# A change to a kernel

A Trainium2 kernel in raw Bass. Each change is traced through the code before it is run; then its result is given, and at the end why.

## The inputs

From the reference program:

~~~python
kernel_name = 'mk_dlrm_tower_d1_rec_r8_499f8b'
~~~

The reference program's inputs, by name, type and shape:

~~~text
dense_ctx: float32 [1024, 16]
ids: int32 [1024, 39]
tbl_0: float32 [12500, 16]
tbl_1: float32 [125000, 16]
tbl_2: float32 [12500, 16]
tbl_3: float32 [125000, 16]
tbl_4: float32 [125000, 16]
tbl_5: float32 [1000, 16]
tbl_6: float32 [1250, 16]
tbl_7: float32 [12500, 16]
tbl_8: float32 [125000, 16]
tbl_9: float32 [12500, 16]
tbl_10: float32 [125000, 16]
tbl_11: float32 [1250, 16]
tbl_12: float32 [1250, 16]
tbl_13: float32 [1250, 16]
tbl_14: float32 [1000, 16]
tbl_15: float32 [125000, 16]
tbl_16: float32 [1000, 16]
tbl_17: float32 [125000, 16]
tbl_18: float32 [12500, 16]
tbl_19: float32 [125000, 16]
tbl_20: float32 [12500, 16]
tbl_21: float32 [125000, 16]
tbl_22: float32 [12500, 16]
tbl_23: float32 [1000, 16]
tbl_24: float32 [125000, 16]
tbl_25: float32 [125000, 16]
tbl_26: float32 [125000, 16]
tbl_27: float32 [125000, 16]
tbl_28: float32 [125000, 16]
tbl_29: float32 [12500, 16]
tbl_30: float32 [1250, 16]
tbl_31: float32 [12500, 16]
tbl_32: float32 [12500, 16]
tbl_33: float32 [12500, 16]
tbl_34: float32 [1250, 16]
tbl_35: float32 [12500, 16]
tbl_36: float32 [1250, 16]
tbl_37: float32 [12500, 16]
tbl_38: float32 [1250, 16]
W_top1: float32 [400, 512]
b_top1: float32 [512]
W_top2: float32 [512, 256]
b_top2: float32 [256]
W_top3: float32 [256, 1]
L0_rec_f0: float32 [1521, 128]
L0_rec_f1: float32 [4992, 128]
L0_rec_f2: float32 [4992, 128]
~~~

## The kernel

This version passes the check below.

~~~python
import concourse.bass as bass
from concourse import mybir
from contextlib import ExitStack
class Linear:
    def __init__(self, register, times, plus):
        self.register, self.times, self.plus = register, times, plus
    def __add__(self, k):
        return Linear(self.register, self.times, self.plus + k)
    def __sub__(self, k):
        return self + -k
    def __mul__(self, k):
        return Linear(self.register, self.times * k, self.plus * k)
    __radd__, __rmul__ = __add__, __mul__
def value(x):
    return x if isinstance(x, int) else x.register * x.times + x.plus
def build_cin_tower(nc, dense_ctx, ids, tables, W_top1, b_top1, W_top2, b_top2, W_top3, f0, f1, f2, out):
    fp32 = mybir.dt.float32
    fp32r = mybir.dt.float32r
    ALU = mybir.AluOpType
    ACT = mybir.ActivationFunctionType
    AX = mybir.AxisListType
    AP = bass.AP
    B, F = ids.shape
    D = tables[0].shape[1]
    M = f0.shape[1]
    P = 128
    CHUNKS = B // P
    GRP = 4
    DB = D // GRP
    N = P // GRP * D
    GROUPS = CHUNKS * GRP
    KK = 3
    SHIFTS = (F + 1) // 2
    T1 = -(-SHIFTS // KK)
    R1 = F * KK
    PARTS = ((0, 1), (1, 4), (4, T1))
    BF = 4
    BLOCKS = -(-F // BF)
    BY_ACT = (0, 3, 5, 8)
    BY_DVE = tuple(b for b in range(BLOCKS) if b not in BY_ACT)
    YBANKS = 5
    J = P // D
    U = P // J
    UG = U // GRP
    FB = F + 1
    H1, H2 = W_top1.shape[1], W_top2.shape[1]
    M1, M2 = H1 // P, H2 // P
    DC = dense_ctx.shape[1]
    LASTC = CHUNKS - 1
    GB = UG * BLOCKS
    ACTS = len(BY_ACT)
    SUMS = F - BF * ACTS
    JOINS = 5
    L1_PROD, L1_HIGH, L1_LOW, L1_MULTIPLY = ([4 * t + at for t in range(T1)] for at in (0, 2, 3, 8))
    X1_HIGH, X1_LOW = 33, 34
    LAG, TR_LAG = 1, 1
    CONTRACT_AT = ((2, 8, 14, 20), (56, 62, 68, 74), (82, 88, 94, 100), (122, 128, 134, 140))
    X0R_SECOND_AT, X0T_AT, X0R_FIRST_AT = 11, (86, 92, 98, 104), 150
    L3_FIELDS = 4
    L3_AT = tuple(26 + 2 * i for i in range(-(-F // L3_FIELDS)))
    TOP1_AT, TOP2_AT, TOP3_AT = (50, 51, 53, 54), (61, 63), 70
    DIAG_AT = ((22, 25, 28, 31), (75, 76, 77, 79), (101, 102, 104, 105), (142, 144, 147, 149))
    STORE_AT = (106, 107, 109, 111)
    GATHERS_FROM = 10
    PER_UNIT = 3
    x0_twice = nc.dram_tensor("x0_twice", [CHUNKS, GRP, 2 * F, N], fp32).ap()
    f0_fg = nc.dram_tensor("f0_fg", [F, 2 * F, M], fp32).ap()
    f0_gf = nc.dram_tensor("f0_gf", [F, 2 * F, M], fp32).ap()
    with ExitStack() as ctx:
        def sb(name, shape, dt=fp32):
            return ctx.enter_context(nc.sbuf_tensor(name, shape, dt))
        def ps(name, shape):
            return ctx.enter_context(nc.psum_tensor(name, shape, fp32))
        def sem(name):
            return ctx.enter_context(nc.semaphore(name))
        w1_high = sb("w1_high", [R1, T1, M], fp32r)
        w1_low = sb("w1_low", [R1, T1, M], fp32r)
        w2_high = sb("w2_high", [P, F, M], fp32r)
        w2_low = sb("w2_low", [P, F, M], fp32r)
        w3 = sb("w3", [P, F, M])
        wt1 = sb("wt1", [P, 3, H1])
        wt1_dense = sb("wt1_dense", [DC, H1])
        wt2 = sb("wt2", [P, M1, H2])
        wt3 = sb("wt3", [P, M2])
        bt1 = sb("bt1", [P, M1])
        bt2 = sb("bt2", [P, M2])
        ident = sb("ident", [P, P])
        own_sample = sb("own_sample", [P, J])
        own_shift = sb("own_shift", [R1, KK])
        keep = sb("keep", [R1, KK])
        ids_sb = sb("ids_sb", [P, F], mybir.dt.int32)
        emb = sb("emb", [P, F, D])
        dense_T = sb("dense_T", [DC, B])
        x0T = sb("x0T", [F, D * P])
        pair_a = sb("pair_a", [R1, N])
        pair_b = sb("pair_b", [R1, T1, N])
        prod = sb("prod", [R1, 2, N])
        prod_high = sb("prod_high", [R1, 2, N], fp32r)
        prod_low = sb("prod_low", [R1, 2, N], fp32r)
        x1_high = sb("x1_high", [P, 2, N], fp32r)
        x1_low = sb("x1_low", [P, 2, N], fp32r)
        scaled_y = sb("scaled_y", [P, 2, ACTS, BF, P])
        sum_y = sb("sum_y", [P, 2, BF, P])
        r1_part = sb("r1_part", [P, U, J])
        r1 = sb("r1", [P, P])
        x2T = sb("x2T", [P, 2, UG, P])
        x0R = sb("x0R", [P, U, FB])
        x0_diag = sb("x0_diag", [P, UG, J, FB])
        cross = sb("cross", [P, P, FB])
        r3 = sb("r3", [P, P])
        h1 = sb("h1", [P, M1, P])
        h2 = sb("h2", [P, M2, P])
        y_sb = sb("y_sb", [1, P])
        scaled_flat = scaled_y[:].rearrange("p a b c n -> p (a b c n)")
        f0_sb = scaled_flat[0:R1, 0:T1 * M].rearrange("p (c m) -> p c m", m=M)
        f0T_sb = scaled_flat[0:R1, T1 * M:2 * T1 * M].rearrange("p (c m) -> p c m", m=M)
        f1_sb = cross[:].rearrange("p b f -> p (b f)")[:, 0:F * M].rearrange("p (f m) -> p f m", m=M)
        dense_sb = x2T[:, 0, 0, :].rearrange("p (c k) -> p c k", k=DC)
        p_x1 = ps("p_x1", [P, N])
        p_y = [ps(f"p_y_{i}", [P, BF * P]) for i in range(YBANKS)]
        p_cross = ps("p_cross", [P, N])
        p_top = ps("p_top", [P, N])
        filter1_copied = sem("filter1_copied")
        filter1_in = sem("filter1_in")
        filter2_in = sem("filter2_in")
        filter3_in = sem("filter3_in")
        top_in = sem("top_in")
        dense_in = sem("dense_in")
        ids_in = sem("ids_in")
        gathered = sem("gathered")
        ident_ready = sem("ident_ready")
        setup_done = sem("setup_done")
        ones_set = sem("ones_set")
        x0_stored = [sem(f"x0_stored_{g}") for g in range(GRP)]
        pair_a_in = sem("pair_a_in")
        pair_b_in = [sem(f"pair_b_in_{i}") for i in range(len(PARTS))]
        weights_high = sem("weights_high")
        weights_split = sem("weights_split")
        prod_ready = sem("prod_ready")
        high_ready = sem("high_ready")
        low_ready = sem("low_ready")
        prod_used = sem("prod_used")
        x1_high_ready = sem("x1_high_ready")
        x1_low_ready = sem("x1_low_ready")
        y_ready = sem("y_ready")
        scaled = sem("scaled")
        summed = sem("summed")
        joined = sem("joined")
        parts_ready = sem("parts_ready")
        r1_ready = sem("r1_ready")
        tr_ready = sem("tr_ready")
        tr_evac = sem("tr_evac")
        diag_ready = sem("diag_ready")
        cross_summed = sem("cross_summed")
        cross_ready = sem("cross_ready")
        top_summed = sem("top_summed")
        top_evac = sem("top_evac")
        out_stored = sem("out_stored")
        def is_last(c, g):
            return isinstance(c, int) and c == LASTC and g == GRP - 1
        def group(c, g):
            return GRP * c + g
        def unit(c, g, u):
            return U * c + UG * g + u
        def after(c, g):
            return (c, g + 1) if g + 1 < GRP else (c + 1, 0)
        def before(c, g):
            return (c, g - 1) if g else (c - 1, GRP - 1)
        def place(x, ring):
            if isinstance(x, int):
                return x % ring
            assert x.times % ring == 0
            return x.plus % ring
        def x0T_bank(c, k):
            return p_y[k] if isinstance(c, int) and c == 0 else p_top
        def tr_x0T(c, k):
            return 6 * c + k
        def tr_x0R(c, k):
            return 6 * c + GRP + k
        def top_use(c, k):
            return 2 + 4 * c + k
        def wait(eng, semaphore, count):
            if not (isinstance(count, int) and count <= 0):
                eng.wait_ge(semaphore, value(count))
        def worked_out(eng, count):
            return count if isinstance(count, int) else eng.snap(eng.to_reg(value(count)))
        def chunks(eng, body, end):
            body(0)
            with eng.Fori(0, LASTC - 2) as before_c:
                body(Linear(before_c, 1, 1))
            body(LASTC - 1)
            body(LASTC)
            if end:
                end()
        def has_second_next(c):
            return isinstance(c, Linear) or c + 2 < CHUNKS
        block = ctx.enter_context(nc.Block())
        @block.sync
        def _(sp):
            sp.dma_start(ids_sb[:], ids[0:P, :]).then_inc(ids_in, 16)
            sp.dma_start(f0_fg[:, 0:F, :], f0.rearrange("(f g) m -> f g m", g=F)).then_inc(filter1_copied, 16)
            sp.dma_start(f0_fg[:, F:2 * F, :], f0.rearrange("(f g) m -> f g m", g=F)).then_inc(filter1_copied, 16)
            sp.dma_start(f0_gf[:, 0:F, :], f0.rearrange("(f g) m -> g f m", g=F)).then_inc(filter1_copied, 16)
            sp.dma_start(f0_gf[:, F:2 * F, :], f0.rearrange("(f g) m -> g f m", g=F)).then_inc(filter1_copied, 16)
            sp.dma_start(dense_sb, dense_ctx.rearrange("(c p) k -> p c k", p=P)).then_inc(dense_in, 16)
            sp.dma_start(f1_sb, f1.rearrange("(f g) m -> g f m", g=P)).then_inc(filter2_in, 16)
            sp.wait_ge(filter1_copied, 64)
            for dst, src in ((f0_sb, f0_fg), (f0T_sb, f0_gf)):
                sp.dma_start(dst, AP(tensor=src.tensor, offset=0,
                                     ap=[[(2 * F + 1) * M, F], [T1 * M, KK], [1, T1 * M]])).then_inc(filter1_in, 16)
            sp.dma_start(w3[:], AP(tensor=f2.tensor, offset=0,
                                   ap=[[M, P], [M * M, F], [1, M]])).then_inc(filter3_in, 16)
            sp.dma_start(wt1[:], W_top1[0:3 * P, :].rearrange("(k p) n -> p k n", p=P)).then_inc(top_in, 16)
            sp.dma_start(wt1_dense[:], W_top1[3 * P:3 * P + DC, :]).then_inc(top_in, 16)
            sp.dma_start(wt2[:], W_top2.rearrange("(k p) n -> p k n", p=P)).then_inc(top_in, 16)
            sp.dma_start(wt3[:], W_top3.rearrange("(k p) n -> p (k n)", p=P),
                         allow_slow_non_contiguous=True).then_inc(top_in, 16)
            sp.dma_start(bt1[:], b_top1.rearrange("(k p) -> p k", p=P),
                         allow_slow_non_contiguous=True).then_inc(top_in, 16)
            sp.dma_start(bt2[:], b_top2.rearrange("(k p) -> p k", p=P),
                         allow_slow_non_contiguous=True).then_inc(top_in, 16)
            def load_ids(c):
                sp.wait_ge(gathered, value(16 * F * c))
                sp.dma_start(ids_sb[:], AP(tensor=ids.tensor, offset=value(P * F * c),
                                           ap=[[F, P], [1, F]])).then_inc(ids_in, 16)
            def first_group(c, g):
                return isinstance(c, int) and c == 0 and g == 0
            def load_pair_b(c, g, part):
                lo, hi = PARTS[part]
                base = value((c * GRP + g) * (2 * F * N) + lo * N)
                stored = worked_out(sp, 16 * (c + 1))
                used = 0 if first_group(c, g) else worked_out(sp, T1 * group(*before(c, g)) + hi)
                sp.wait_ge(x0_stored[g], stored)
                if not first_group(c, g):
                    sp.wait_ge(prod_ready, used)
                sp.dma_start(pair_b[:, lo:hi, :].rearrange("p c n -> p (c n)"),
                             AP(tensor=x0_twice.tensor, offset=base,
                                ap=[[N, F], [T1 * N, KK], [1, (hi - lo) * N]])).then_inc(pair_b_in[part], 16)
            def load_pair_a(c, g):
                base = value((c * GRP + g) * (2 * F * N))
                stored = worked_out(sp, 16 * (c + 1))
                used = 0 if first_group(c, g) else worked_out(sp, T1 * group(c, g))
                sp.wait_ge(x0_stored[g], stored)
                if not first_group(c, g):
                    sp.wait_ge(prod_ready, used)
                sp.dma_start(pair_a[:], AP(tensor=x0_twice.tensor, offset=base,
                                           ap=[[N, F], [0, KK], [1, N]])).then_inc(pair_a_in, 16)
            def load_pairs(c, g):
                for part in range(len(PARTS) - 1):
                    load_pair_b(c, g, part)
                load_pair_a(c, g)
                load_pair_b(c, g, len(PARTS) - 1)
            load_ids(1)
            load_pair_a(0, 0)
            for part in range(len(PARTS)):
                load_pair_b(0, 0, part)
            load_pairs(0, 1)
            def body(c):
                for g in range(GRP):
                    if g == GRP - 1 and has_second_next(c):
                        load_ids(c + 2)
                    two_on = after(*after(c, g))
                    if not (isinstance(two_on[0], int) and two_on[0] >= CHUNKS):
                        load_pairs(*two_on)
            chunks(sp, body, None)
            sp.wait_ge(out_stored, 16 * CHUNKS)
        @block.gpsimd
        def _(pool):
            pool.memset(ident[:], 0.0).then_inc(ident_ready, 1)
            pool.wait_ge(ident_ready, 1)
            pool.affine_select(out=ident[:], in_=ident[:], compare_op=ALU.not_equal, fill=1.0, base=0,
                               pattern=[[-1, P]], channel_multiplier=1).then_inc(ident_ready, 1)
            def gather_waits(c):
                pool.wait_ge(ids_in, value(16 * (c + 1)))
                if not (isinstance(c, int) and c == 0):
                    pool.wait_ge(tr_ready, value(tr_x0T(c - 1, GRP - 1) + 1))
            def gather(fields):
                for f in fields:
                    pool.indirect_dma_start(emb[:, f, :], None, tables[f],
                                            bass.IndirectOffsetOnAxis(ap=ids_sb[:, f:f + 1], axis=0)
                                            ).then_inc(gathered, 16)
            def join(c, g, u):
                n = unit(c, g, u)
                blocks = scaled_y[:, u % 2]
                pool.wait_ge(scaled, value(ACTS * n + 3))
                pool.tensor_tensor(blocks[:, 1], blocks[:, 1], blocks[:, 2], ALU.add).then_inc(joined, 1)
                pool.wait_ge(scaled, value(ACTS * n + 4))
                pool.wait_ge(joined, value(JOINS * n + 1))
                pool.tensor_tensor(blocks[:, 1], blocks[:, 1], blocks[:, 3], ALU.add).then_inc(joined, 1)
                pool.wait_ge(summed, value(SUMS * (n + 1)))
                pool.wait_ge(joined, value(JOINS * n + 2))
                pool.tensor_tensor(blocks[:, 1], blocks[:, 1], sum_y[:, u % 2], ALU.add).then_inc(joined, 1)
                pool.wait_ge(joined, value(JOINS * n + 3))
                pool.tensor_tensor(blocks[:, 1, 0:2], blocks[:, 1, 0:2], blocks[:, 1, 2:4], ALU.add).then_inc(joined, 1)
                if UG * g + u == GATHERS_FROM and has_second_next(c):
                    gather_waits(c + 2)
                pool.wait_ge(joined, value(JOINS * n + 4))
                wait(pool, cross_summed, UG * (group(c, g) - 1))
                pool.tensor_tensor(x2T[:, g % 2, u, :], blocks[:, 1, 0, :], blocks[:, 1, 1, :],
                                   ALU.add).then_inc(joined, 1)
            gather_waits(0)
            gather(range(F))
            gather_waits(1)
            gather(range(PER_UNIT * (U - GATHERS_FROM)))
            def body(c):
                for i in range(U):
                    join(c, i // UG, i % UG)
                    if i >= GATHERS_FROM:
                        done, there = PER_UNIT * (i - GATHERS_FROM), has_second_next(c)
                    else:
                        done = PER_UNIT * (U - GATHERS_FROM + i)
                        there = not isinstance(c, int) or c < LASTC
                    if there:
                        gather(range(min(done, F), min(done + PER_UNIT, F)))
            chunks(pool, body, None)
        @block.vector
        def _(dve):
            dve.memset(x0R[:, :, F:FB], 1.0).then_inc(ones_set, 1)
            dve.wait_ge(ident_ready, 2)
            dve.reduce_sum(own_sample[:], ident[:].rearrange("p (d j) -> p j d", j=J), AX.X).then_inc(setup_done, 1)
            dve.reduce_sum(own_shift[:], ident[0:R1, 0:R1].rearrange("p (f k) -> p k f", k=KK),
                           AX.X).then_inc(setup_done, 1)
            dve.wait_ge(setup_done, 2)
            dve.tensor_scalar(keep[:], own_shift[:], -1.0, 1.0, ALU.mult, ALU.add).then_inc(setup_done, 1)
            dve.wait_ge(filter1_in, 32)
            dve.wait_ge(setup_done, 3)
            dve.tensor_scalar(f0T_sb[:, 0, :], f0T_sb[:, 0, :], keep[:, 0:1], None, ALU.mult).then_inc(setup_done, 1)
            dve.wait_ge(setup_done, 4)
            dve.tensor_tensor(f0_sb, f0_sb, f0T_sb, ALU.add).then_inc(setup_done, 1)
            dve.wait_ge(setup_done, 5)
            dve.tensor_scalar(f0_sb[:, T1 - 1, :], f0_sb[:, T1 - 1, :], keep[:, KK - 1:KK], None,
                              ALU.mult).then_inc(setup_done, 1)
            dve.wait_ge(setup_done, 6)
            for n, (low, whole, high) in enumerate(((w1_low, f0_sb, w1_high), (w2_low, f1_sb, w2_high))):
                dve.wait_ge(weights_high, n + 1)
                dve.tensor_tensor(low[:], whole, high[:].bitcast(fp32), ALU.subtract).then_inc(weights_split, 1)
            def form(c, g, t):
                n = T1 * group(c, g) + t
                if t == 0:
                    dve.wait_ge(pair_a_in, value(16 * (group(c, g) + 1)))
                for part in range(len(PARTS)):
                    if t == PARTS[part][0]:
                        dve.wait_ge(pair_b_in[part], value(16 * (group(c, g) + 1)))
                wait(dve, low_ready, n - 1)
                dve.tensor_tensor(prod[:, place(n, 2), :], pair_b[:, t, :], pair_a[:], ALU.mult).then_inc(prod_ready, 1)
            def low(c, g, t):
                n = T1 * group(c, g) + t
                dve.wait_ge(high_ready, value(n + 1))
                wait(dve, prod_used, n - 1)
                dve.tensor_tensor(prod_low[:, place(n, 2), :], prod[:, place(n, 2), :],
                                  prod_high[:, place(n, 2), :].bitcast(fp32), ALU.subtract).then_inc(low_ready, 1)
            def x1_in(c, g):
                dve.wait_ge(x1_high_ready, value(group(c, g) + 1))
                dve.tensor_tensor(x1_low[:, g % 2, :], p_x1[:], x1_high[:, g % 2, :].bitcast(fp32),
                                  ALU.subtract).then_inc(x1_low_ready, 1)
                dve.reduce_sum(r1_part[:, UG * g:UG * (g + 1), :],
                               p_x1[:].rearrange("p (u d j) -> p u j d", d=D, j=J), AX.X).then_inc(parts_ready, 1)
            def r1_out(c):
                dve.wait_ge(parts_ready, value(GRP * (c + 1)))
                if not (isinstance(c, int) and c == 0):
                    dve.wait_ge(top_summed, value(top_use(c - 1, 1) + 1))
                dve.tensor_copy(r1[:], r1_part[:].rearrange("p u j -> p (u j)")).then_inc(r1_ready, 1)
                dve.wait_ge(r1_ready, value(c + 1))
            def sum_block(c, g, u, b):
                n = unit(c, g, u)
                k = BLOCKS * u + b
                first = b == BY_DVE[0]
                dve.wait_ge(y_ready, value(GB * group(c, g) + k + 1))
                if first:
                    dve.wait_ge(scaled, value(ACTS * n + 1))
                    wait(dve, joined, JOINS * (n - 1))
                    if g % 2 == 0 and u == 0:
                        dve.wait_ge(tr_evac, value(tr_x0R(c, g // 2) + 1))
                for f in range(BF * b, min(BF * (b + 1), F)):
                    i = f % BF
                    at = BF * BY_DVE.index(b) + i
                    if not first:
                        dve.wait_ge(summed, value(SUMS * n + at - BF + 1))
                    dve.scalar_tensor_tensor(sum_y[:, u % 2, i, :], p_y[k % YBANKS][:, i * P:(i + 1) * P],
                                             x0R[:, UG * g + u, f:f + 1],
                                             scaled_y[:, u % 2, 0, i, :] if first else sum_y[:, u % 2, i, :],
                                             ALU.mult, ALU.add).then_inc(summed, 1)
            for t in range(T1):
                form(0, 0, t)
                if t:
                    low(0, 0, t - 1)
            low(0, 0, T1 - 1)
            x1_in(0, 0)
            def body(c):
                for g in range(GRP):
                    for k in range(GB):
                        if k % BLOCKS in BY_DVE:
                            sum_block(c, g, k // BLOCKS, k % BLOCKS)
                        if g == GRP - 1 and k == X1_LOW - 1:
                            r1_out(c)
                        if not is_last(c, g):
                            if k in L1_PROD:
                                form(*after(c, g), L1_PROD.index(k))
                            if k in L1_LOW:
                                low(*after(c, g), L1_LOW.index(k))
                            if k == X1_LOW:
                                x1_in(*after(c, g))
            chunks(dve, body, None)
        @block.scalar
        def _(act):
            def evac(dst, idx, src):
                act.wait_ge(tr_ready, value(idx + 1))
                act.activation(dst, src, ACT.Copy).then_inc(tr_evac, 1)
            def x0T_batch(c, k):
                if k == 0 and not (isinstance(c, int) and c == 0):
                    for g in range(GRP):
                        act.wait_ge(x0_stored[g], value(16 * c))
                evac(x0T[:].rearrange("f (u d j) -> f d u j", d=D, j=J)[:, DB * k:DB * (k + 1)], tr_x0T(c, k),
                     x0T_bank(c, k)[0:F, :].rearrange("f (d u j) -> f d u j", u=U, j=J))
            def x0_store(c, g):
                act.wait_ge(tr_evac, value(tr_x0T(c, GRP - 1) + 1))
                cols = slice(g * N, (g + 1) * N)
                base = (c * GRP + g) * (2 * F * N)
                act.dma_start(AP(tensor=x0_twice.tensor, offset=value(base), ap=[[N, F], [F * N, 2], [1, N]]),
                              x0T[:, cols].unsqueeze(1).broadcast_to([F, 2, N])).then_inc(x0_stored[g], 16)
            def x0R_batch(c, k):
                used = UG * 2 * (2 * (c - 1) + k + 1)
                wait(act, summed, SUMS * used)
                wait(act, scaled, ACTS * used)
                wait(act, diag_ready, J * 2 * (2 * (c - 1) + k + 1))
                evac(x0R[:, 8 * k:8 * k + 8, 0:F], tr_x0R(c, k),
                     p_top[:, 0:8 * FB].rearrange("p (u f) -> p u f", f=FB)[:, :, 0:F])
            def high(c, g, t):
                n = T1 * group(c, g) + t
                act.wait_ge(prod_ready, value(n + 1))
                wait(act, prod_used, n - 1)
                act.activation(prod_high[:, place(n, 2), :], prod[:, place(n, 2), :], ACT.Copy).then_inc(high_ready, 1)
            def x1_out(c, g):
                act.wait_ge(prod_used, value(T1 * (group(c, g) + 1)))
                wait(act, y_ready, GB * (group(c, g) - 1))
                act.activation(x1_high[:, g % 2, :], p_x1[:], ACT.Copy).then_inc(x1_high_ready, 1)
            def scale_block(c, g, u, b):
                n = unit(c, g, u)
                k = BLOCKS * u + b
                a = BY_ACT.index(b)
                act.wait_ge(y_ready, value(GB * group(c, g) + k + 1))
                if a == 0:
                    wait(act, joined, JOINS * (n - 1))
                    if g % 2 == 0 and u == 0:
                        act.wait_ge(tr_evac, value(tr_x0R(c, g // 2) + 1))
                for i in range(BF):
                    last = act.activation(scaled_y[:, u % 2, a, i, :], p_y[k % YBANKS][:, i * P:(i + 1) * P], ACT.Copy,
                                          scale=x0R[:, UG * g + u, BF * b + i:BF * b + i + 1])
                last.then_inc(scaled, 1)
            def diag(c, g, part):
                if g % 2 == 0 and part == 0:
                    act.wait_ge(tr_evac, value(tr_x0R(c, g // 2) + 1))
                for j in range(J // 4 * part, J // 4 * (part + 1)):
                    act.activation(x0_diag[:, :, j, :], x0R[:, UG * g:UG * (g + 1), :], ACT.Copy,
                                   scale=own_sample[:, j:j + 1]).then_inc(diag_ready, 1)
            def cross_out(c, g, units):
                for u in units:
                    act.wait_ge(cross_summed, value(UG * group(c, g) + u + 1))
                    at = J * (UG * g + u)
                    act.activation(cross[:, at:at + J, :].rearrange("p b f -> p (b f)"),
                                   p_cross[:, 0:J * FB], ACT.Copy).then_inc(cross_ready, 1)
            def r3_out(c):
                act.wait_ge(top_summed, value(top_use(c, 0) + 1))
                act.activation(r3[:], p_top[:, 0:P], ACT.Copy).then_inc(top_evac, 1)
            def h1_out(c):
                act.wait_ge(top_summed, value(top_use(c, 1) + 1))
                for m in range(M1):
                    last = act.activation(h1[:, m, :], p_top[:, m * P:(m + 1) * P], ACT.Relu, bias=bt1[:, m:m + 1])
                last.then_inc(top_evac, 1)
            def h2_out(c):
                act.wait_ge(top_summed, value(top_use(c, 2) + 1))
                for m in range(M2):
                    last = act.activation(h2[:, m, :], p_top[:, m * P:(m + 1) * P], ACT.Relu, bias=bt2[:, m:m + 1])
                last.then_inc(top_evac, 1)
            def y_out(c):
                act.wait_ge(top_summed, value(top_use(c, 3) + 1))
                act.activation(y_sb[:], p_top[0:1, 0:P], ACT.Copy).then_inc(top_evac, 1)
                act.wait_ge(top_evac, value(top_use(c, 3) + 1))
                act.dma_start(AP(tensor=out.tensor, offset=value(c * P), ap=[[P, 1], [1, P]]), y_sb[:]).then_inc(out_stored, 16)
            def evacuate(c, t):
                first = isinstance(c, int) and c == 0
                for k in range(GRP):
                    if t in CONTRACT_AT[k] and (k or not first):
                        cross_out(*before(c, k), (CONTRACT_AT[k].index(t),))
                if not first:
                    if t == L3_AT[-1]:
                        r3_out(c - 1)
                    if t == TOP1_AT[-1]:
                        act.wait_ge(top_in, 96)
                        h1_out(c - 1)
                    if t == TOP2_AT[-1]:
                        h2_out(c - 1)
                    if t == TOP3_AT:
                        y_out(c - 1)
            def evacuate_transposes(c, t):
                if t == X0R_SECOND_AT:
                    x0R_batch(c, 1)
                if not (isinstance(c, int) and c == LASTC):
                    if t in X0T_AT:
                        x0T_batch(c + 1, X0T_AT.index(t))
                    if t == X0R_FIRST_AT:
                        x0R_batch(c + 1, 0)
            for k in range(2):
                act.wait_ge(top_summed, k + 1)
                act.activation(dense_T[:, k * N:(k + 1) * N], p_top[0:DC, :], ACT.Copy).then_inc(top_evac, 1)
            act.wait_ge(setup_done, 6)
            act.activation(w1_high[:], f0_sb, ACT.Copy).then_inc(weights_high, 1)
            act.wait_ge(filter2_in, 16)
            act.activation(w2_high[:], f1_sb, ACT.Copy).then_inc(weights_high, 1)
            for k in range(GRP):
                x0T_batch(0, k)
            for g in range(GRP):
                x0_store(0, g)
            act.wait_ge(ones_set, 1)
            x0R_batch(0, 0)
            for t in range(T1):
                high(0, 0, t)
            x1_out(0, 0)
            act.wait_ge(weights_split, 2)
            def body(c):
                for g in range(GRP):
                    for k in range(GB):
                        t = GB * g + k
                        if k % BLOCKS in BY_ACT:
                            scale_block(c, g, k // BLOCKS, k % BLOCKS)
                        if not is_last(c, g):
                            if k in L1_HIGH:
                                high(*after(c, g), L1_HIGH.index(k))
                            if k == X1_HIGH:
                                x1_out(*after(c, g))
                        evacuate(c, t - LAG)
                        evacuate_transposes(c, t - TR_LAG)
                        if t in DIAG_AT[g]:
                            diag(c, g, DIAG_AT[g].index(t))
                        if t in STORE_AT and not (isinstance(c, int) and c == LASTC):
                            x0_store(c + 1, STORE_AT.index(t))
                if not (isinstance(c, int) and c == 0):
                    act.wait_ge(out_stored, value(16 * c))
            def end():
                cross_out(LASTC, GRP - 1, range(UG))
                r3_out(LASTC)
                h1_out(LASTC)
                h2_out(LASTC)
                y_out(LASTC)
            chunks(act, body, end)
        @block.tensor
        def _(pe):
            def x0T_waits(c, k):
                if k == 0:
                    pe.wait_ge(gathered, value(16 * F * (c + 1)))
                if not (isinstance(c, int) and c == 0):
                    if k == 0:
                        pe.wait_ge(top_evac, value(top_use(c - 1, 0)))
                    pe.wait_ge(tr_evac, value(tr_x0T(c, k)))
            def x0T_batch(c, k):
                for i in range(DB):
                    last = pe.transpose(x0T_bank(c, k)[0:F, i * P:(i + 1) * P], emb[:, :, DB * k + i], ident[:])
                last.then_inc(tr_ready, 1)
            def x0R_waits(c, k):
                pe.wait_ge(tr_evac, value(tr_x0T(c, GRP - 1) + 1))
                wait(pe, tr_evac, tr_x0R(c, k))
            def x0R_batch(c, k):
                for i in range(8):
                    u = 8 * k + i
                    last = pe.transpose(p_top[:, i * FB:i * FB + F], x0T[:, u * P:(u + 1) * P],
                                        ident[0:F, 0:F])
                last.then_inc(tr_ready, 1)
            def contract(c, g, units):
                for u in units:
                    n = unit(c, g, u)
                    if u == 0:
                        pe.wait_ge(diag_ready, value(J * (group(c, g) + 1)))
                    pe.wait_ge(joined, value(JOINS * (n + 1)))
                    wait(pe, cross_ready, n)
                    pe.matmul(p_cross[:, 0:J * FB], x2T[:, g % 2, u, :],
                              x0_diag[:, u, :, :].rearrange("p j f -> p (j f)"),
                              start=True, stop=True).then_inc(cross_summed, 1)
            def layer3(c, fields):
                for f in fields:
                    if f == 0:
                        pe.wait_ge(cross_ready, value(U * (c + 1)))
                        pe.wait_ge(filter3_in, 16)
                        pe.wait_ge(top_evac, value(top_use(c, 0)))
                        if not (isinstance(c, int) and c == LASTC):
                            pe.wait_ge(tr_evac, value(tr_x0R(c + 1, 1) + 1))
                    last = pe.matmul(p_top[:, 0:P], w3[:, f, :], cross[:, :, f], start=(f == 0), stop=(f == F - 1))
                    if f == F - 1:
                        last.then_inc(top_summed, 1)
            def top1(c, part):
                if part == 0:
                    pe.wait_ge(top_evac, value(top_use(c, 1)))
                    pe.wait_ge(r1_ready, value(c + 1))
                    pe.wait_ge(top_in, 96)
                cols = slice(part * P, (part + 1) * P)
                pe.matmul(p_top[:, cols], wt1[:, 0, cols], r1[:], start=True, stop=False)
                pe.matmul(p_top[:, cols], wt1[:, 1, cols], cross[:, :, F], start=False, stop=False)
                pe.matmul(p_top[:, cols], wt1[:, 2, cols], r3[:], start=False, stop=False)
                last = pe.matmul(p_top[:, cols], wt1_dense[:, cols], dense_T[:, bass.ds(value(c * P), P)],
                                 start=False, stop=True)
                if part == M1 - 1:
                    last.then_inc(top_summed, 1)
            def top2(c, part):
                if part == 0:
                    pe.wait_ge(top_evac, value(top_use(c, 2)))
                for k in range(M1):
                    last = pe.matmul(p_top[:, part * P:(part + 1) * P], wt2[:, k, part * P:(part + 1) * P], h1[:, k, :],
                                     start=(k == 0), stop=(k == M1 - 1))
                if part == M2 - 1:
                    last.then_inc(top_summed, 1)
            def top3(c):
                pe.wait_ge(top_evac, value(top_use(c, 3)))
                for k in range(M2):
                    last = pe.matmul(p_top[0:1, 0:P], wt3[:, k:k + 1], h2[:, k, :], start=(k == 0), stop=(k == M2 - 1))
                last.then_inc(top_summed, 1)
            def ahead(c, t):
                if t == X0R_SECOND_AT:
                    x0R_waits(c, 1)
                if isinstance(c, int) and c == LASTC:
                    return
                if t in X0T_AT:
                    x0T_waits(c + 1, X0T_AT.index(t))
                if t == X0R_FIRST_AT:
                    x0R_waits(c + 1, 0)
            def between(c, t):
                first = isinstance(c, int) and c == 0
                final = isinstance(c, int) and c == LASTC
                for k in range(GRP):
                    if t in CONTRACT_AT[k] and (k or not first):
                        contract(*before(c, k), (CONTRACT_AT[k].index(t),))
                if not first:
                    if t in L3_AT:
                        at = L3_FIELDS * L3_AT.index(t)
                        layer3(c - 1, range(at, min(at + L3_FIELDS, F)))
                    if t in TOP1_AT:
                        top1(c - 1, TOP1_AT.index(t))
                    if t in TOP2_AT:
                        top2(c - 1, TOP2_AT.index(t))
                    if t == TOP3_AT:
                        top3(c - 1)
                if t == X0R_SECOND_AT:
                    x0R_batch(c, 1)
                if not final:
                    if t in X0T_AT:
                        x0T_batch(c + 1, X0T_AT.index(t))
                    if t == X0R_FIRST_AT:
                        x0R_batch(c + 1, 0)
            def layer1(c, g, t):
                n = T1 * group(c, g) + t
                at = place(n, 2)
                if t == 0:
                    wait(pe, parts_ready, group(c, g))
                pe.wait_ge(low_ready, value(n + 1))
                pe.matmul(p_x1[:], w1_high[:, t, :], prod_high[:, at, :], start=(t == 0), stop=False)
                pe.matmul(p_x1[:], w1_low[:, t, :], prod_high[:, at, :], start=False, stop=False)
                pe.matmul(p_x1[:], w1_high[:, t, :], prod_low[:, at, :], start=False,
                          stop=(t == T1 - 1)).then_inc(prod_used, 1)
            def layer2(c, g, u, b):
                k = BLOCKS * u + b
                if k == 0:
                    pe.wait_ge(x1_low_ready, value(group(c, g) + 1))
                if not (isinstance(c, int) and GB * group(c, g) + k < YBANKS):
                    back = U * BLOCKS + BLOCKS * UG * g + k - YBANKS
                    n, old = U * (c - 1) + back // BLOCKS, back % BLOCKS
                    if old in BY_ACT:
                        pe.wait_ge(scaled, value(ACTS * n + BY_ACT.index(old) + 1))
                    else:
                        pe.wait_ge(summed, value(SUMS * n + min(BF * (BY_DVE.index(old) + 1), SUMS)))
                columns = slice(u * P, (u + 1) * P)
                fields = slice(BF * b, min(BF * (b + 1), F))
                bank = p_y[k % YBANKS][:, 0:(fields.stop - fields.start) * P]
                high, low = (w[:, fields, :].rearrange("p f m -> p (f m)") for w in (w2_high, w2_low))
                pe.matmul(bank, x1_high[:, g % 2, columns], high, start=True, stop=False)
                pe.matmul(bank, x1_high[:, g % 2, columns], low, start=False, stop=False)
                ahead(c, GB * g + k)
                pe.matmul(bank, x1_low[:, g % 2, columns], high, start=False, stop=True).then_inc(y_ready, 1)
            pe.wait_ge(ident_ready, 2)
            pe.wait_ge(dense_in, 16)
            for k in range(2):
                wait(pe, top_evac, k)
                for i in range(4):
                    last = pe.transpose(p_top[0:DC, i * P:(i + 1) * P], dense_sb[:, 4 * k + i, :], ident[:])
                last.then_inc(top_summed, 1)
            for k in range(GRP):
                x0T_waits(0, k)
                x0T_batch(0, k)
            pe.wait_ge(top_evac, 2)
            x0R_waits(0, 0)
            x0R_batch(0, 0)
            pe.wait_ge(weights_split, 2)
            for t in range(T1):
                layer1(0, 0, t)
            def body(c):
                for g in range(GRP):
                    for k in range(GB):
                        layer2(c, g, k // BLOCKS, k % BLOCKS)
                        if k in L1_MULTIPLY and not is_last(c, g):
                            layer1(*after(c, g), L1_MULTIPLY.index(k))
                        between(c, GB * g + k)
            def end():
                contract(LASTC, GRP - 1, range(UG))
                layer3(LASTC, range(F))
                for part in range(M1):
                    top1(LASTC, part)
                for part in range(M2):
                    top2(LASTC, part)
                top3(LASTC)
            chunks(pe, body, end)
def kernel(**inputs):
    import numpy as np
    import concourse.bacc as bacc
    from concourse.bass_utils import run_bass_kernel_spmd
    nc = bacc.Bacc("TRN2", target_bir_lowering=False, num_devices=1)
    arrays, handles = {}, {}
    for name, value in inputs.items():
        a = np.ascontiguousarray(value)
        arrays[f"in_{name}"] = a
        handles[name] = nc.dram_tensor(f"in_{name}", a.shape, mybir.dt.from_np(a.dtype), kind="ExternalInput").ap()
    batch, fields = inputs["ids"].shape
    out = nc.dram_tensor("out", (batch, 1), mybir.dt.float32, kind="ExternalOutput").ap()
    build_cin_tower(nc, handles["dense_ctx"], handles["ids"], [handles[f"tbl_{f}"] for f in range(fields)],
                    handles["W_top1"], handles["b_top1"], handles["W_top2"], handles["b_top2"], handles["W_top3"],
                    handles["L0_rec_f0"], handles["L0_rec_f1"], handles["L0_rec_f2"], out)
    r = run_bass_kernel_spmd(nc, [arrays], core_ids=[0])
    return r.results[0]["out"]
~~~

## The check

Each version is built for the chip and then run in the instruction-level simulator with its race detector on. The run must end, and the outputs must be finite and agree with the reference within bounds. A version can fail by a data race, a semaphore race, a deadlock, NaN or inf, wrong values, a read of memory that it has not written, or a refusal by the build. The simulator fills memory that was never written with NaN and refuses most reads of bytes that still belong to an earlier tile.

## Change 1, to the kernel above

~~~diff
--- before.py
+++ after.py
@@ -54,13 +54,14 @@
     L1_PROD, L1_HIGH, L1_LOW, L1_MULTIPLY = ([4 * t + at for t in range(T1)] for at in (0, 2, 3, 8))
     X1_HIGH, X1_LOW = 33, 34
     LAG, TR_LAG = 1, 1
-    CONTRACT_AT = ((2, 8, 14, 20), (56, 62, 68, 74), (82, 88, 94, 100), (122, 128, 134, 140))
+    CONTRACT_AT = ((8, 14, 20, 26), (62, 68, 74, 79), (88, 94, 100, 106), (128, 134, 140, 146))
     X0R_SECOND_AT, X0T_AT, X0R_FIRST_AT = 11, (86, 92, 98, 104), 150
     L3_FIELDS = 4
-    L3_AT = tuple(26 + 2 * i for i in range(-(-F // L3_FIELDS)))
-    TOP1_AT, TOP2_AT, TOP3_AT = (50, 51, 53, 54), (61, 63), 70
-    DIAG_AT = ((22, 25, 28, 31), (75, 76, 77, 79), (101, 102, 104, 105), (142, 144, 147, 149))
+    L3_AT = tuple(32 + 2 * i for i in range(-(-F // L3_FIELDS)))
+    TOP1_AT, TOP2_AT, TOP3_AT = (55, 57, 58, 60), (66, 67), 73
+    DIAG_AT = ((29, 31, 34, 37), (80, 81, 82, 83), (107, 110, 112, 115), (147, 149, 152, 155))
     STORE_AT = (106, 107, 109, 111)
+    X2T_HIGH_BEFORE, X2T_LOW_BEFORE, X0R_LOW_AFTER = 7, 6, 2
     GATHERS_FROM = 10
     PER_UNIT = 3
     x0_twice = nc.dram_tensor("x0_twice", [CHUNKS, GRP, 2 * F, N], fp32).ap()
@@ -104,8 +105,13 @@
         r1_part = sb("r1_part", [P, U, J])
         r1 = sb("r1", [P, P])
         x2T = sb("x2T", [P, 2, UG, P])
+        x2T_high = sb("x2T_high", [P, 2, P], fp32r)
+        x2T_low = sb("x2T_low", [P, 2, P], fp32r)
         x0R = sb("x0R", [P, U, FB])
-        x0_diag = sb("x0_diag", [P, UG, J, FB])
+        x0R_high = sb("x0R_high", [P, U // 2, FB], fp32r)
+        x0R_low = sb("x0R_low", [P, U, FB])
+        diag_high = sb("diag_high", [P, UG, J, FB], fp32r)
+        diag_low = sb("diag_low", [P, UG, J, FB], fp32r)
         cross = sb("cross", [P, P, FB])
         r3 = sb("r3", [P, P])
         h1 = sb("h1", [P, M1, P])
@@ -150,6 +156,10 @@
         r1_ready = sem("r1_ready")
         tr_ready = sem("tr_ready")
         tr_evac = sem("tr_evac")
+        x2T_high_ready = sem("x2T_high_ready")
+        x2T_low_ready = sem("x2T_low_ready")
+        x0R_high_ready = sem("x0R_high_ready")
+        x0R_low_ready = sem("x0R_low_ready")
         diag_ready = sem("diag_ready")
         cross_summed = sem("cross_summed")
         cross_ready = sem("cross_ready")
@@ -355,6 +365,14 @@
                                   ALU.subtract).then_inc(x1_low_ready, 1)
                 dve.reduce_sum(r1_part[:, UG * g:UG * (g + 1), :],
                                p_x1[:].rearrange("p (u d j) -> p u j d", d=D, j=J), AX.X).then_inc(parts_ready, 1)
+            def x2T_in(c, g, u):
+                dve.wait_ge(x2T_high_ready, value(unit(c, g, u) + 1))
+                dve.tensor_tensor(x2T_low[:, u % 2, :], x2T[:, g % 2, u, :], x2T_high[:, u % 2, :].bitcast(fp32),
+                                  ALU.subtract).then_inc(x2T_low_ready, 1)
+            def x0R_in(c, k):
+                dve.wait_ge(x0R_high_ready, value(2 * c + k + 1))
+                dve.tensor_tensor(x0R_low[:, 8 * k:8 * k + 8, :], x0R[:, 8 * k:8 * k + 8, :],
+                                  x0R_high[:].bitcast(fp32), ALU.subtract).then_inc(x0R_low_ready, 1)
             def r1_out(c):
                 dve.wait_ge(parts_ready, value(GRP * (c + 1)))
                 if not (isinstance(c, int) and c == 0):
@@ -386,11 +404,20 @@
                     low(0, 0, t - 1)
             low(0, 0, T1 - 1)
             x1_in(0, 0)
+            x0R_in(0, 0)
             def body(c):
                 for g in range(GRP):
                     for k in range(GB):
+                        t = GB * g + k
                         if k % BLOCKS in BY_DVE:
                             sum_block(c, g, k // BLOCKS, k % BLOCKS)
+                        for i in range(GRP):
+                            if t + X2T_LOW_BEFORE in CONTRACT_AT[i] and (i or not (isinstance(c, int) and c == 0)):
+                                x2T_in(*before(c, i), CONTRACT_AT[i].index(t + X2T_LOW_BEFORE))
+                        if t == X0R_SECOND_AT + X0R_LOW_AFTER:
+                            x0R_in(c, 1)
+                        if t == X0R_FIRST_AT + X0R_LOW_AFTER and not (isinstance(c, int) and c == LASTC):
+                            x0R_in(c + 1, 0)
                         if g == GRP - 1 and k == X1_LOW - 1:
                             r1_out(c)
                         if not is_last(c, g):
@@ -400,7 +427,10 @@
                                 low(*after(c, g), L1_LOW.index(k))
                             if k == X1_LOW:
                                 x1_in(*after(c, g))
-            chunks(dve, body, None)
+            def end():
+                for u in range(UG):
+                    x2T_in(LASTC, GRP - 1, u)
+            chunks(dve, body, end)
         @block.scalar
         def _(act):
             def evac(dst, idx, src):
@@ -422,9 +452,12 @@
                 used = UG * 2 * (2 * (c - 1) + k + 1)
                 wait(act, summed, SUMS * used)
                 wait(act, scaled, ACTS * used)
-                wait(act, diag_ready, J * 2 * (2 * (c - 1) + k + 1))
+                wait(act, diag_ready, 2 * J * 2 * (2 * (c - 1) + k + 1))
                 evac(x0R[:, 8 * k:8 * k + 8, 0:F], tr_x0R(c, k),
                      p_top[:, 0:8 * FB].rearrange("p (u f) -> p u f", f=FB)[:, :, 0:F])
+                wait(act, x0R_low_ready, 2 * c + k)
+                act.wait_ge(tr_evac, value(tr_x0R(c, k) + 1))
+                act.activation(x0R_high[:], x0R[:, 8 * k:8 * k + 8, :], ACT.Copy).then_inc(x0R_high_ready, 1)
             def high(c, g, t):
                 n = T1 * group(c, g) + t
                 act.wait_ge(prod_ready, value(n + 1))
@@ -447,12 +480,18 @@
                     last = act.activation(scaled_y[:, u % 2, a, i, :], p_y[k % YBANKS][:, i * P:(i + 1) * P], ACT.Copy,
                                           scale=x0R[:, UG * g + u, BF * b + i:BF * b + i + 1])
                 last.then_inc(scaled, 1)
+            def x2T_out(c, g, u):
+                n = unit(c, g, u)
+                act.wait_ge(joined, value(JOINS * (n + 1)))
+                wait(act, cross_summed, n - 1)
+                act.activation(x2T_high[:, u % 2, :], x2T[:, g % 2, u, :], ACT.Copy).then_inc(x2T_high_ready, 1)
             def diag(c, g, part):
                 if g % 2 == 0 and part == 0:
-                    act.wait_ge(tr_evac, value(tr_x0R(c, g // 2) + 1))
+                    act.wait_ge(x0R_low_ready, value(2 * c + g // 2 + 1))
                 for j in range(J // 4 * part, J // 4 * (part + 1)):
-                    act.activation(x0_diag[:, :, j, :], x0R[:, UG * g:UG * (g + 1), :], ACT.Copy,
-                                   scale=own_sample[:, j:j + 1]).then_inc(diag_ready, 1)
+                    for parts, whole in ((diag_high, x0R), (diag_low, x0R_low)):
+                        act.activation(parts[:, :, j, :], whole[:, UG * g:UG * (g + 1), :], ACT.Copy,
+                                       scale=own_sample[:, j:j + 1]).then_inc(diag_ready, 1)
             def cross_out(c, g, units):
                 for u in units:
                     act.wait_ge(cross_summed, value(UG * group(c, g) + u + 1))
@@ -523,6 +562,9 @@
                         t = GB * g + k
                         if k % BLOCKS in BY_ACT:
                             scale_block(c, g, k // BLOCKS, k % BLOCKS)
+                        for i in range(GRP):
+                            if t + X2T_HIGH_BEFORE in CONTRACT_AT[i] and (i or not (isinstance(c, int) and c == 0)):
+                                x2T_out(*before(c, i), CONTRACT_AT[i].index(t + X2T_HIGH_BEFORE))
                         if not is_last(c, g):
                             if k in L1_HIGH:
                                 high(*after(c, g), L1_HIGH.index(k))
@@ -530,14 +572,19 @@
                                 x1_out(*after(c, g))
                         evacuate(c, t - LAG)
                         evacuate_transposes(c, t - TR_LAG)
-                        if t in DIAG_AT[g]:
-                            diag(c, g, DIAG_AT[g].index(t))
+                        for i in range(GRP):
+                            if t in DIAG_AT[i]:
+                                diag(c, i, DIAG_AT[i].index(t))
                         if t in STORE_AT and not (isinstance(c, int) and c == LASTC):
                             x0_store(c + 1, STORE_AT.index(t))
                 if not (isinstance(c, int) and c == 0):
                     act.wait_ge(out_stored, value(16 * c))
             def end():
-                cross_out(LASTC, GRP - 1, range(UG))
+                for u in range(UG):
+                    x2T_out(LASTC, GRP - 1, u)
+                    if u:
+                        cross_out(LASTC, GRP - 1, (u - 1,))
+                cross_out(LASTC, GRP - 1, (UG - 1,))
                 r3_out(LASTC)
                 h1_out(LASTC)
                 h2_out(LASTC)
@@ -569,12 +616,14 @@
                 for u in units:
                     n = unit(c, g, u)
                     if u == 0:
-                        pe.wait_ge(diag_ready, value(J * (group(c, g) + 1)))
-                    pe.wait_ge(joined, value(JOINS * (n + 1)))
+                        pe.wait_ge(diag_ready, value(2 * J * (group(c, g) + 1)))
+                    pe.wait_ge(x2T_low_ready, value(n + 1))
                     wait(pe, cross_ready, n)
-                    pe.matmul(p_cross[:, 0:J * FB], x2T[:, g % 2, u, :],
-                              x0_diag[:, u, :, :].rearrange("p j f -> p (j f)"),
-                              start=True, stop=True).then_inc(cross_summed, 1)
+                    high, low = (x0[:, u, :, :].rearrange("p j f -> p (j f)") for x0 in (diag_high, diag_low))
+                    bank = p_cross[:, 0:J * FB]
+                    pe.matmul(bank, x2T_high[:, u % 2, :], high, start=True, stop=False)
+                    pe.matmul(bank, x2T_high[:, u % 2, :], low, start=False, stop=False)
+                    pe.matmul(bank, x2T_low[:, u % 2, :], high, start=False, stop=True).then_inc(cross_summed, 1)
             def layer3(c, fields):
                 for f in fields:
                     if f == 0:
~~~

### Trace

1. Hunks in order.
- Schedule constants: `CONTRACT_AT`, `L3_AT`, `TOP*_AT` and `DIAG_AT` move later; three new offsets appear.
- Buffers: new `x2T_high/low`, `x0R_high/low`, `diag_high/low`; `x0_diag` goes.
- Four new semaphores.
- VectorE: `x2T_in`, `x0R_in`, their call sites and a tail.
- ScalarE: `x0R_batch` gains a rounding copy, `x2T_out` is new, `diag` makes two copies per j, and the diag dispatch and the tail change.
- TensorE: `contract` becomes three fp32r matmuls into `p_cross`.

2. Sizes. `DIAG_AT` and `BLOCKS` with `X1_HIGH = 33` fit D=16, J=8, U=16, UG=4, BLOCKS=10, GB=40, T1=7; the setup, which zeroes one spare shift, fits F=39, FB=40. Dense batches of 2×512 give B=1024, CHUNKS=8. A chunk has t=0..159. Space: the old tensors add up to about 189.6 KB per partition. The growth is 2048 + 1280 + 2560 + 10240 − 5120 = 11008 bytes, giving about 200.6 KB. The Trainium skill's SBUF page gives about 208 KiB (212992 bytes) usable, so it fits with about 12 KB left.

3. Operand legality. `contract` uses `x2T_high[:, u % 2, :]` [128,128] and `diag_high[:, u]` as 320 columns, both fp32r, output 320 fp32 = 1280 bytes in one bank. Each fp32r operand is written as fp32r by an ACT Copy or a DVE subtract, the form `x1_high`/`x1_low` use. `x0R_low` is fp32, read only by ACT. DVE inputs start at partition 0, all in SBUF. GpSimd gains nothing. No illegal operand appears.

4. Values. `diag_high` rounds x0R times 0 or 1, so it equals `x0R_high` on the chosen entries; `diag_low` holds x0R − x0R_high, rounded. High·high + high·low + low·high leaves only low·low and a rounding. The ones column gives high 1, low 0. `start=True` stands on the first matmul only, and a bank holds one group at a time. The product is the former one.

5. Are the x0R parts written before use? ACT evacuates x0R, executes `act.wait_ge(tr_evac, value(tr_x0R(c, k) + 1))`, then writes all 40 columns of `x0R_high`; column 39 is set, since ACT waited on `ones_set`. DVE waits `x0R_high_ready >= 2c+k+1`. Batch order is (0,0), (0,1), (1,0), so counts 1, 2, 3 match. `diag` waits `x0R_low_ready >= 2c+g//2+1`: group 0 needs 1 and group 2 needs 2 at c=0. Groups 1 and 3 follow on the same queue. Written before read.

6. Can those buffers be overwritten early? `x0R_high`: ACT waits `x0R_low_ready >= 2c+k`, all earlier subtracts. `x0R` and `x0R_low` half k: `diag_ready >= 2*J*2*(2*(c-1)+k+1)`. For c=1, k=0 this is 32: groups 0 and 1, 16 increments each. For c=1, k=1 it is 64, all four groups. `x0R_in` follows that wait through `x0R_high_ready`. The previous DVE read of x0R in `x0R_in` finished before those diags, which had waited on `x0R_low_ready`. Closed by the doubled count.

7. Could `diag` overwrite a group that `contract` still reads? There is one buffer set for all groups, and `diag` has no explicit wait on `cross_summed`. ACT's earlier `cross_out` supplies it:
- group 0: contract of the previous group ends at t=26, cross_out at ACT t=27, diag from 29;
- group 1: contract ends at 79, cross_out at 80, diag at 80;
- group 2: 106, 107, 107;
- group 3: 146, 147, 147.
In the equal cases `evacuate(c, t - LAG)` stands before the diag loop, and its wait is `cross_summed >= UG*group+u+1`. Diag for group 1 now runs with g=2, so the old dispatch on `DIAG_AT[g]` would miss it; the new loop over i catches it. Safe by order.

8. Does `contract` see full diags? It waits `2*J*(group+1)` at u=0. Diag ends 37, 83, 115, 155 against contract starts 62, 88, 128 and 8 of the next chunk. The count is exact and the producers come earlier.

9. x2T parts. For unit n, ACT waits `joined >= 5(n+1)` and `cross_summed >= n-1`, the contract of n−2 that used the same slot u%2. DVE waits `x2T_high_ready >= n+1`, subtracts, and PE waits `x2T_low_ready >= n+1`. For n=0 and 1 the slot wait is skipped, with nothing to protect. For n=2 it asks 1, contract of unit 0. `x2T_low` is protected by the same chain. Pool overwrites x2T after `cross_summed >= UG*(group-1)`, and that contract follows both the ACT and the DVE read. No unordered reuse.

10. Can the in-order queues block one another? ACT splits at contract−7, DVE at −6.
- Slot wait: u=3 of group 0 (contract 79) has ACT at 72, and needs contract u=1 at 68. For u=0 (contract 88) ACT is at 81 and needs u=2 at 74. Spacing 6 gives −12 against −7. All earlier.
- Data wait: contract (c,3,3) is at t=26 next chunk, ACT at 19, after unit 15 ended at 159.
- Pool: group 2's join starts with y of t=80 and needs contracts of group 0, last at 79, whose inputs are units 0..3, already joined. Group 3 (t=120) needs 106; next group 0 (160) needs 146; next group 1 (t=40) needs 26.
- Pool's gather wait at unit 10 needs PE's transpose at 104; the contract before it, at 100, needs only unit 6. No cycle.

11. x0R handshake. At t=11 PE transposes, ACT evacuates at 12 having waited for the DVE subtract of t=152 of the chunk before, DVE subtracts at 13. At 150, 151, 152 likewise, with the last chunk excluded by `c == LASTC` on all three engines. In setup `x0R_in(0, 0)` comes after `x1_in`, and ACT's batch comes before `high`. Nothing waits backwards.

12. p_top and cross. Layer 3 runs t=32..50, after cross_out at 27 and the x0R evacuation at 12; r3 evacuates at 51; top1 is 55..60, h1 at 61; top2 66..67, h2 at 68; top3 73, y at 74; x0T begins at 86. Each use is still gated by `top_evac` or `tr_evac`. `cross` is first rewritten by cross_out at t=63, after `h1_out` at 61 waited for top1, the last reader. That was the tight move, and it holds.

13. Tail. ACT: split 0, split 1, cross_out 0, split 2, cross_out 1, split 3, cross_out 2, cross_out 3. PE's contract 1 needs cross_out 0; split 2 needs contract 0; split 3 needs contract 1. DVE subtracts four in order. Order and counts match and it ends.

14. Each new semaphore has one incrementing engine and counts only up, so a threshold cannot be met by another producer.

15. Weighing: no fault was found. The riskiest new access is the write of `diag_high` for group 1 at t=80, directly after the contract at t=79; it is closed by `cross_out`'s `cross_summed` wait in `evacuate`, ahead on ACT. The forecast is that the version passes.

Verdict before the run: it passes the check (chance of passing: 88 in 100).

### Result

The version passed the check.

## Why change 1 passed

A near version deadlocked:

~~~text
DeadlockException: Deadlock detected!
simulate(): machine quiescent with 6 timeline(s) still parked — deadlock:
  Core 0: PE waits for ACT, ACT waits for PE.
  The program has branches, so an instruction said to be still to come may never run.
  Core 0: PE is stuck at I-10380 (EventSemaphore, just before kernel.py:623): diag_ready (Sem139) is 16 and must be >= 32. ACT I-7470 (Activation, kernel.py:493) would add 1, but comes 52 instructions after I-7396, where ACT is stuck; 175 more instructions would add to it.
[cut]
~~~

From that version to this one:

~~~diff
--- before.py
+++ after.py
@@ -573,6 +573,7 @@
                         evacuate(c, t - LAG)
                         evacuate_transposes(c, t - TR_LAG)
-                        if t in DIAG_AT[g]:
-                            diag(c, g, DIAG_AT[g].index(t))
+                        for i in range(GRP):
+                            if t in DIAG_AT[i]:
+                                diag(c, i, DIAG_AT[i].index(t))
                         if t in STORE_AT and not (isinstance(c, int) and c == LASTC):
                             x0_store(c + 1, STORE_AT.index(t))
~~~

`DIAG_AT[1]` is now `(80, 81, 82, 83)`. With GB = 40 those steps run while the loop has g = 2. The old test `if t in DIAG_AT[g]` looks for 80 in `DIAG_AT[2]`, which is `(107, 110, 112, 115)`, so group 1's copies would never be issued. The other three lists stay inside their own group's window.

The near version kept that test. Its message has PE waiting for `diag_ready` >= 32 with the value at 16. That is `2 * J * (group(c, g) + 1)` with J = 8 and group 1 of chunk 0, while only group 0's 16 increments arrived. ACT sits behind PE, likely at the `cross_summed` wait of `cross_out` at t = 89. The later diag increments named in the message come after that point.

This version searches every list with `for i in range(GRP)` and calls `diag(c, i, ...)`, so group 1's copies precede its contract at t = 88. Before the change, `DIAG_AT[1]` was `(75, 76, 77, 79)`, inside g = 1, and the old test found it.

Issuing at t = 80 also keeps the single diag buffer safe. `evacuate(c, t - LAG)` runs first on ACT, and its `cross_out` waits for group 0's contract at t = 79, the last reader. The rule comes from the code: a count is met only if enough increments of its semaphore are issued and do not stand behind a wait for work that the waiter issues after its own counted wait.

On a chip. No chip run of this version is shown, and a pass in the simulator leaves that open.

The trace in hindsight. Step 7 decided it: it found that group 1's diag runs with g=2 and that "the new loop over i catches it", which is the line the near version lacked. One statement is false and one is loose. The loose one is in step 10, "Spacing 6 gives −12 against −7". The spacing is not always 6; for the contract at 79 the partner is at 68, so −11, still earlier than −7. The false one is in step 11, "ACT evacuates at 12 having waited for the DVE subtract": in `x0R_batch` the wait on `x0R_low_ready` stands after `evac` and guards only the copy into `x0R_high`, as step 5 has the order; the evacuation is still safe, because that subtract reads the other half of `x0R`. The other recounted figures hold, including step 2's 200.6 KB, which is exactly 200628 bytes. The pass settles for the simulator the doubts over slot reuse, queue blocking and space.

To carry over. When a schedule list moves steps across a group boundary, check that the code dispatching them does not select the list by the group of the current step, and that each producer is still issued before its counted wait.
